# A change to a kernel

A Trainium2 kernel in raw Bass. Each change is traced through the code before it is run; then its result is given, and at the end why.

## The inputs

The reference program's inputs, by name, type and shape:

~~~text
L0_attn_hidden_states: float32 [16, 512, 128]
L0_attn_c_attn_w: float32 [128, 384]
L0_attn_c_attn_b: float32 [384]
L0_attn_c_proj_w: float32 [128, 128]
L0_attn_c_proj_b: float32 [128]
L0_ffn_k0: bool [256, 512]
L0_ffn_k1: bool [512, 512]
L0_ffn_k2: bool [512, 128]
L0_ffn_s0: float32 []
L0_ffn_s1: float32 []
L0_ffn_s2: float32 []
~~~

## The kernel

This version passes the check below.

~~~python
from contextlib import ExitStack
from itertools import zip_longest
import concourse.bass as bass
from concourse import mybir
F32 = mybir.dt.float32
F32R = mybir.dt.float32r
BF16 = mybir.dt.bfloat16
ALU = mybir.AluOpType
ACT = mybir.ActivationFunctionType
AX = mybir.AxisListType
HEADS = 16
FOCUS = 1.6
EPS = 1e-5
NEG = -3.0e38
PLACES = (
    ("xT", 2, (0, 0), (0, 0)),
    ("ffn1_2", -2, (0, 1), (0, 2)),
    ("ffn1_3", -2, (0, 2), (0, 3)),
    ("q", 2, (0, 3), (0, 4)),
    ("k", 2, (0, 4), (0, 5)),
    ("ffn2T", -2, (0, 5), (0, 7)),
    ("v", 1, (0, 7), (0, 8)),
    ("ffn2", -2, (0, 9), (0, 9)),
    ("rowmax1", 0, (1, 0), (1, 1)),
    ("tok_0", -1, (1, 1), (1, 1)),
    ("tok_1", -1, (1, 2), (1, 2)),
    ("attnT", -1, (1, 4), (1, 4)),
    ("proj", -1, (1, 6), (1, 7)),
    ("x1T", -1, (2, 5), (2, 5)),
    ("ffn0_0", -1, (2, 8), (2, 8)),
    ("ffn0_1", -1, (2, 9), (2, 9)),
    ("ffn0_2", -1, (3, 0), (3, 1)),
    ("ffn0_3", -1, (3, 1), (3, 3)),
    ("rowmax0", 1, (3, 3), (3, 4)),
    ("ffn1_0", -1, (3, 6), (3, 7)),
    ("ffn1_1", -1, (3, 8), (3, 9)),
)
PLACES_OF_END = (
    ("ffn1_2", -2, (0, 0), (0, 1)),
    ("tok_0", -1, (0, 8), (0, 8)),
    ("tok_1", -1, (0, 9), (0, 9)),
    ("attnT", -1, (1, 0), (1, 0)),
    ("proj", -1, (1, 1), (1, 1)),
    ("ffn1_3", -2, (1, 2), (1, 2)),
    ("ffn2T", -2, (1, 3), (1, 6)),
    ("x1T", -1, (1, 4), (1, 4)),
    ("ffn0_0", -1, (2, 8), (2, 8)),
    ("ffn0_1", -1, (2, 9), (2, 9)),
    ("ffn2", -2, (3, 0), (3, 1)),
    ("ffn0_2", -1, (3, 0), (3, 1)),
    ("ffn0_3", -1, (3, 1), (3, 3)),
    ("ffn1_0", -1, (3, 6), (3, 7)),
    ("ffn1_1", -1, (3, 8), (3, 9)),
)
BATCH_OF = {what: batch for what, batch, _, _ in PLACES}
FFN2_STEPS = ((0, 5), (0, 5), (0, 6), (0, 6))
FFN2_STEPS_OF_END = ((1, 3), (1, 3), (1, 3), (1, 5))
SPLIT_STEPS = {"x1T": (2, 6), "ffn0_0": (2, 9), "ffn0_1": (3, 0), "ffn0_2": (3, 2), "ffn0_3": (3, 3),
              "ffn1_0": (3, 7), "ffn1_1": (3, 9), "ffn1_2": (0, 3), "ffn1_3": (0, 4)}
LAST_SPLIT_OF_END = (1, 3)
NEGMAX_ROWS = ((3, 5), (1, 2))
LN_STATS = ((1, 8), (2, 1))
LN_VAR = ((1, 9), (2, 2))
LN_STATS_OF_END = ((1, 2), (3, 4))
LN_VAR_OF_END = ((1, 2), (3, 5))
MAX_TWICE = ((0, 1), (0, 3), (0, 5))
MAX_IN_FRONT = len(MAX_TWICE)
MAX_NONE = ((2, 1), (2, 2), (2, 7))
COPIES = tuple((a, c, odd) for a in range(2) for c in range(2) for odd in range(2))
COPIES_OF_POOL = ((0, 0, 1), (0, 1, 1), (1, 0, 1), (1, 1, 0), (1, 1, 1))
POOL_COPIES_FOR = ((0, 0), (0, 1))
COPIES_IN_FRONT = 5
SUM_STEPS = (1, 3, 5, 7)
SUMS_OUT = 8
class At:
    def __init__(self, c):
        self.c = c
    def __add__(self, k):
        return At(self.c + k)
    def times(self, per, plus=0):
        return self.c * per + plus
    def of_parity(self, per, plus=0):
        return self.c // 2 * per + plus
    @property
    def parity(self):
        return self.c % 2
def block_kernel(nc, x, w_qkv, b_qkv, w_proj, b_proj, k0, k1, k2, s0, s1, s2, out):
    B, S, D = x.shape
    H, R = HEADS, D // HEADS
    P = 128
    T = S // P
    F = k0.shape[1]
    FT = F // P
    SCALE = float(R) ** -0.5
    G = 4
    STEPS = 10
    HALF = H // 2
    SLOT, ODD = 16, 25
    MAX_RING = 3
    ROW_TILE, QK_ROWS = 64, 32
    ALL_ROWS = QK_ROWS + 3
    FIRST, LAST = -2, B + 1
    assert (D, H, T, FT, R) == (128, 16, 4, 4, 8)
    def live(b):
        return 0 <= b.c < B
    def kinds(half, odd):
        return [(half, odd, t) for t in range(STEPS)]
    MAX_ORDER = (kinds(0, 1)[:MAX_IN_FRONT] + kinds(0, 0) + kinds(0, 1)[MAX_IN_FRONT:]
                 + kinds(1, 0) + kinds(1, 1))
    def behind_attention(n):
        return n.c == B
    def places(n):
        return PLACES_OF_END if behind_attention(n) else PLACES
    used_before = {FIRST: 0}
    for n in range(FIRST, LAST + 1):
        used_before[n + 1] = used_before[n] + sum(0 <= n + d < B for _, d, _, _ in places(At(n)))
    def use(n, what):
        table = places(n)
        before = [d for _, d, _, _ in table[:[w for w, _, _, _ in table].index(what)]]
        i = used_before[n.c] + sum(0 <= n.c + d < B for d in before)
        return i % 2, i // 2 + 1
    def use_of(b, what):
        return use(b + -BATCH_OF[what], what)
    with ExitStack() as ctx:
        def sb(name, shape, dt=F32):
            return ctx.enter_context(nc.sbuf_tensor(name, shape, dt))
        def sem(name):
            return ctx.enter_context(nc.semaphore(name))
        score_ps = ctx.enter_context(nc.psum_tensor("score_ps", [P, 2, S], F32))
        max_ps = ctx.enter_context(nc.psum_tensor("max_ps", [P, MAX_RING, S], F32))
        av_ps = ctx.enter_context(nc.psum_tensor("av_ps", [P, S], F32))
        bank_ps = ctx.enter_context(nc.psum_tensor("bank_ps", [P, 2, S], F32))
        ident = sb("ident", [P, P])
        ident_bf = sb("ident_bf", [P, P], BF16)
        future = sb("future", [P, S], BF16)
        mult = sb("mult", [P, T, 3])
        minus_half = sb("minus_half", [P, T])
        exp_one = sb("exp_one", [1, 1])
        wv = sb("wv", [P, D])
        wqk = sb("wqk", [P, 2, P])
        wp = sb("wp", [P, D])
        bqk = sb("bqk", [P, 2])
        bv = sb("bv", [P, D])
        bp = sb("bp", [P, D])
        scales = sb("scales", [P, 3])
        scales2 = sb("scales2", [P, 3])
        w0 = sb("w0", [P, F], F32R)
        w1 = sb("w1", [P, FT, F], F32R)
        w2 = sb("w2", [P, FT, D], F32R)
        stack = [sb(f"stack{i}", [P, HALF, 2, S], F32R) for i in range(2)]
        x_in = sb("x_in", [P, T, D])
        x_res = sb("x_res", [P, T, D])
        xT = [sb(f"xT{i}", [P, S]) for i in range(2)]
        parts = [sb(f"parts{i}", [P, 4, S], F32R) for i in range(2)]
        vaug = [sb(f"vaug{i}", [P, T, HALF, ODD + R + 1]) for i in range(2)]
        rowmax = sb("rowmax", [P, 2, T, HALF])
        rowmax_rest = sb("rowmax_rest", [P, 2, T, HALF])
        rowmax_parts = sb("rowmax_parts", [P, 2, T, 2, 3, G], BF16)
        e = [sb(f"e{i}", [P, STEPS, S]) for i in range(2)]
        avT = sb("avT", [P, 2, S])
        recip = sb("recip", [P, 2, 2 * H])
        attn = sb("attn", [P, T, D])
        attnT = sb("attnT", [P, S])
        res1 = sb("res1", [P, T, D])
        stats = sb("stats", [P, T, 6])
        moments = sb("moments", [P, T, 2])
        var_eps = sb("var_eps", [P, 2, T])
        rstd = sb("rstd", [P, 2, T])
        neg_mean = sb("neg_mean", [P, 2, T])
        shift = sb("shift", [P, 2, T])
        full = sb("full", [P, 2, S])
        x1_hi = sb("x1_hi", [P, S], F32R)
        x1_lo = sb("x1_lo", [P, S], F32R)
        rowmaxT = x1_lo[0:3 * HALF, :]
        h_hi = [sb(f"h{i}_hi", [P, FT, S], F32R) for i in range(2)]
        h_lo = [sb(f"h{i}_lo", [P, FT, S], F32R) for i in range(2)]
        res2 = sb("res2", [P, T, D])
        raw0 = e[0][:, 0:2, :].rearrange("p a s -> p (a s)").bitcast(mybir.dt.uint8)[:, 0:2 * F]
        raw1 = e[0][:, 2:4, :].rearrange("p a s -> p (a s)").bitcast(mybir.dt.uint8)[:, 0:FT * F]
        raw2 = e[0][:, 4:5, :].rearrange("p a s -> p (a s)").bitcast(mybir.dt.uint8)[:, 0:FT * D]
        w0_half = e[0][:, 5, :]
        wqk_in = e[1][:, 1, 0:2 * D]
        minus_ones = e[1][0:3, 0, :]
        w_loaded = sem("w_loaded")
        wqk_loaded = sem("wqk_loaded")
        bqk_loaded = sem("bqk_loaded")
        ffn_loaded = sem("ffn_loaded")
        consts_step = sem("consts_step")
        consts_ready = sem("consts_ready")
        ones_in = [sem(f"ones{i}_in") for i in range(2)]
        setup_step = sem("setup_step")
        x_loaded = sem("x_loaded")
        xres_loaded = sem("xres_loaded")
        xres_biased = sem("xres_biased")
        bank_full = [sem(f"bank{i}_full") for i in range(2)]
        bank_free = [sem(f"bank{i}_free") for i in range(2)]
        split_step = sem("split_step")
        stacked = [[sem(f"stacked{i}_half{half}") for half in range(2)] for i in range(2)]
        stacked_by_pool = [[sem(f"stacked{i}_half{half}_by_pool") for half in range(2)] for i in range(2)]
        v_ready = sem("v_ready")
        max_scored = sem("max_scored")
        max_taken = sem("max_taken")
        rowmax_step = sem("rowmax_step")
        rowmax_in = [sem(f"rowmax_in{i}") for i in range(2)]
        scored = sem("scored")
        exped = sem("exped")
        masked = sem("masked")
        summed = sem("summed")
        av_out = sem("av_out")
        recip_ready = sem("recip_ready")
        ln_step = [sem(f"ln{i + 1}_step") for i in range(2)]
        rstd_ready = [sem(f"rstd{i + 1}_ready") for i in range(2)]
        split_ready = sem("split_ready")
        stored = sem("stored")
        x_tok = x.rearrange("b (t p) d -> b p t d", p=P)
        out_tok = out.rearrange("b (t p) d -> b p t d", p=P)
        block = ctx.enter_context(nc.Block())
        def run(iteration):
            for n in range(FIRST, LAST + 1):
                iteration(At(n))
        def wait_stacked(eng, b, half):
            by_pool = [c for c, h in POOL_COPIES_FOR if h == half and c % 2 == b.parity]
            copies = len(COPIES) * (b.c // 2 + 1) - len(COPIES_OF_POOL) * len(by_pool)
            eng.wait_ge(stacked[b.parity][half], 16 * copies)
            if b.c < 2 and by_pool:
                eng.wait_ge(stacked_by_pool[b.parity][half], 16 * len(COPIES_OF_POOL))
        def wait_full(eng, u):
            eng.wait_ge(bank_full[u[0]], u[1])
        def wait_free(eng, u):
            eng.wait_ge(bank_free[u[0]], u[1])
        def max_steps(n, g, t):
            each = [2 if (g_, t_) in MAX_TWICE else 0 if (g_, t_) in MAX_NONE else 1
                    for g_ in range(G) for t_ in range(STEPS)]
            first = sum(each[:STEPS * g + t])
            for i in range(first, first + each[STEPS * g + t]):
                b = n + 1 if i >= STEPS else n
                if live(b):
                    yield b, (i - STEPS) % (G * STEPS)
        def head(g, j):
            return HALF * (g // 2) + 2 * j + g % 2
        def last_batch(b):
            return b.c == B - 1
        def res1_of(b):
            return x_in if last_batch(b) else res1
        def split_by_dve(b, what):
            return last_batch(b) or (behind_attention(b + 2) and what == "ffn1_3")
        def split_step_of(n, what):
            return LAST_SPLIT_OF_END if behind_attention(n) and what == "ffn1_3" else SPLIT_STEPS[what]
        def full_slot(b, k):
            return (b.c * 9 + k) % 2
        def copy(eng, b, half, a, c, odd):
            row = ROW_TILE * odd + R * (2 * a + c)
            col = 64 * half + 32 * odd
            return eng.dma_start(stack[b.parity][row:row + R, G * half:G * half + G, :, :].bitcast(F32),
                                 parts[b.parity][col:col + 32, a:c + 3:c + 2 - a, :].bitcast(F32))
        @block.sync
        def _(sp):
            sp.dma_start(x_in[:], x_tok[0]).then_inc(x_loaded, 16)
            sp.dma_start(wqk_in, w_qkv[:, 0:2 * D]).then_inc(wqk_loaded, 16)
            sp.dma_start(wv[:], w_qkv[:, 2 * D:3 * D]).then_inc(w_loaded, 16)
            sp.dma_start(bv[:], b_qkv[2 * D:3 * D].partition_broadcast(P)).then_inc(w_loaded, 16)
            sp.dma_start(bp[:], b_proj.partition_broadcast(P)).then_inc(w_loaded, 16)
            sp.dma_start(wp[:], w_proj).then_inc(w_loaded, 16)
            sp.dma_start(raw0.rearrange("p (a n) -> p a n", a=2),
                         k0.rearrange("(a p) n -> p a n", p=P)).then_inc(ffn_loaded, 16)
            sp.dma_start(raw1.rearrange("p (a n) -> p a n", a=FT),
                         k1.rearrange("(a p) n -> p a n", p=P)).then_inc(ffn_loaded, 16)
            sp.dma_start(raw2.rearrange("p (a n) -> p a n", a=FT),
                         k2.rearrange("(a p) n -> p a n", p=P)).then_inc(ffn_loaded, 16)
            for i, s in enumerate((s0, s1, s2)):
                sp.dma_start(scales[:, i:i + 1], s.partition_broadcast(P)).then_inc(ffn_loaded, 16)
            sp.wait_ge(consts_ready, 1)
            for i in range(2):
                for odd in range(2):
                    sp.dma_start(stack[i][ROW_TILE * odd + QK_ROWS:ROW_TILE * odd + ALL_ROWS, :, 1, :].bitcast(F32),
                                 minus_ones.unsqueeze(1).broadcast_to([3, HALF, S])).then_inc(ones_in[i], 16)
            def stack_half(b, half, high):
                pool_does = COPIES_OF_POOL if (b.c, half) in POOL_COPIES_FOR else ()
                issued = 0
                for a, c, odd in COPIES:
                    if (a + c == 0) in high and (a, c, odd) not in pool_does:
                        if b.c == 1 and issued == COPIES_IN_FRONT:
                            sp.wait_ge(rowmax_in[half], 32)
                        issued += 1
                        copy(sp, b, half, a, c, odd).then_inc(stacked[b.parity][half], 16)
            def store(b):
                sp.wait_ge(ln_step[1], b.times(4, 4))
                sp.dma_start(out_tok[b.times(1)], res2[:]).then_inc(stored, 16)
            def later_half(n):
                b = n + 1
                if not live(b) or (b.c == 0):
                    return
                sp.wait_ge(split_step, b.times(1, 1))
                if b.c == 1:
                    sp.wait_ge(stacked[b.parity][0], len(COPIES) * 16)
                if live(n + -1):
                    sp.wait_ge(scored, (n + -1).times(G * STEPS, 4 * STEPS))
                stack_half(b, 1, (True, False))
            def earlier_half(n):
                b = n + 2
                if not live(b):
                    return
                if b.c == 0:
                    wait_free(sp, use_of(b, "q"))
                    wait_free(sp, use_of(b, "k"))
                    stack_half(b, 0, (True,))
                    sp.wait_ge(split_step, 1)
                    stack_half(b, 0, (False,))
                    stack_half(b, 1, (True, False))
                    return
                sp.wait_ge(split_step, b.times(1, 1))
                if live(n):
                    sp.wait_ge(scored, n.times(G * STEPS, 2 * STEPS))
                else:
                    sp.wait_ge(stacked_by_pool[0][1], 16 * len(COPIES_OF_POOL))
                stack_half(b, 0, (True, False))
            def iteration(n):
                later_half(n)
                b = n + 3
                if live(b):
                    wait_full(sp, use_of(b + -1, "xT"))
                    sp.dma_start(x_in[:], x_tok[b.times(1)]).then_inc(x_loaded, 16)
                earlier_half(n)
                if live(n + 1):
                    sp.wait_ge(rowmax_in[0], (n + 1).times(32, 32))
                if live(n):
                    if n.c > 0:
                        wait_free(sp, use_of(n + -1, "proj"))
                    sp.dma_start(x_res[:], x_tok[n.times(1)]).then_inc(xres_loaded, 16)
                if live(n + -2):
                    store(n + -2)
            run(iteration)
            sp.wait_ge(stored, 16 * B)
        @block.gpsimd
        def _(pool):
            step = 0
            for t, v in ((ident, 0.0), (ident_bf, 0.0), (future, 0.0), (mult, FOCUS)):
                nc.gpsimd.memset(t[:], v).then_inc(consts_step, 1)
                step += 1
            nc.gpsimd.memset(minus_half[:], -0.5).then_inc(consts_step, 1)
            nc.gpsimd.memset(minus_ones, -1.0).then_inc(consts_step, 1)
            step += 2
            pool.wait_ge(consts_step, step)
            for t in (ident, ident_bf):
                nc.gpsimd.affine_select(out=t[:], in_=t[:], compare_op=ALU.not_equal, fill=1.0, base=0,
                                        pattern=[[-1, P]], channel_multiplier=1).then_inc(consts_step, 1)
            latest = future[:, S - P:S]
            nc.gpsimd.affine_select(out=latest, in_=latest, compare_op=ALU.is_ge, fill=NEG, base=0,
                                    pattern=[[-1, P]], channel_multiplier=1).then_inc(consts_step, 1)
            first_end = max(1, S // 3)
            second_end = max(first_end + 1, 2 * S // 3)
            step += 3
            for h, base, sign in ((0, first_end - 1, -1), (1, -first_end, 1), (2, -second_end, 1),
                                  (1, second_end - 1, -1)):
                pool.wait_ge(consts_step, step)
                nc.gpsimd.affine_select(out=mult[:, :, h:h + 1], in_=mult[:, :, h:h + 1], compare_op=ALU.is_ge,
                                        fill=1.0, base=base, pattern=[[sign * P, T], [0, 1]],
                                        channel_multiplier=sign).then_inc(consts_step, 1)
                step += 1
            pool.wait_ge(consts_step, step)
            nc.gpsimd.memset(recip[:], 1.0).then_inc(consts_ready, 1)
            pool.wait_ge(consts_ready, 1)
            def copies(b, half):
                for a, c, odd in COPIES_OF_POOL:
                    if b.c == 0 and half == 0:
                        if a + c == 0:
                            wait_free(pool, use_of(b, "q"))
                            wait_free(pool, use_of(b, "k"))
                        else:
                            pool.wait_ge(split_step, 1)
                    copy(pool, b, half, a, c, odd).then_inc(stacked_by_pool[b.parity][half], 16)
            def split(b):
                wait_free(pool, use_of(b, "q"))
                wait_free(pool, use_of(b, "k"))
                pt = parts[b.parity]
                nc.gpsimd.tensor_tensor(pt[:, 1:4:2, :], pt[:, 1:4:2, :].bitcast(F32), pt[:, 0:4:2, :].bitcast(F32),
                                        ALU.subtract).then_inc(split_step, 1)
            def mask(n, g, k):
                buf = e[g % 2]
                if k == 0:
                    after, blocks = 4, (buf[:, 0:4, 0:P],)
                elif k == 1:
                    after, blocks = 8, (buf[:, 4:8, 0:P], buf[:, 4:8, 3 * P:S])
                else:
                    halves = buf[:, 8:10, :].rearrange("p h (a c) -> p (h a) c", c=2 * P)
                    after, blocks = 10, (halves[:, :, 0:P],)
                pool.wait_ge(exped, n.times(G * STEPS, STEPS * g + after))
                for ap in blocks:
                    last = nc.gpsimd.affine_select(out=ap, in_=ap, compare_op=ALU.is_ge, fill=0.0, base=0,
                                                   pattern=[[0, 4], [1, P]], channel_multiplier=-1)
                last.then_inc(masked, 1)
            def low_part_by_pool(b, layer, m):
                what, k = f"ffn{layer}_{m}", 1 + FT * layer + m
                hi, whole = h_hi[layer][:, m, :], full[:, full_slot(b, k), :]
                wait_free(pool, use_of(b, what))
                nc.gpsimd.tensor_tensor(h_lo[layer][:, m, :], whole, hi.bitcast(F32),
                                        ALU.subtract).then_inc(split_ready, 1)
            def split_rowmax(b, half):
                m, r = (z[:, half].rearrange("p t (o h) -> p t o h", o=2) for z in (rowmax, rowmax_rest))
                hi, mid, lo = (rowmax_parts[:, half, :, :, i, :] for i in range(3))
                pool.wait_ge(max_taken, b.times(G * STEPS, 2 * STEPS * (half + 1)))
                if b.c > 0:
                    wait_full(pool, use_of(b + -1, f"rowmax{half}"))
                nc.gpsimd.tensor_copy(hi, m).then_inc(rowmax_step, 1)
                pool.wait_ge(rowmax_step, b.times(8, 4 * half + 1))
                nc.gpsimd.tensor_tensor(r, m, hi, ALU.subtract).then_inc(rowmax_step, 1)
                pool.wait_ge(rowmax_step, b.times(8, 4 * half + 2))
                nc.gpsimd.tensor_copy(mid, r).then_inc(rowmax_step, 1)
                pool.wait_ge(rowmax_step, b.times(8, 4 * half + 3))
                nc.gpsimd.tensor_tensor(lo, r, mid, ALU.subtract).then_inc(rowmax_step, 1)
            def normalise_tokens(b, i):
                pool.wait_ge(ln_step[i], b.times(4, 3))
                nc.gpsimd.tensor_tensor(rstd[:, i, :], var_eps[:, i, :], minus_half[:],
                                        ALU.pow).then_inc(rstd_ready[i], 1)
                pool.wait_ge(rstd_ready[i], b.times(2, 1))
                nc.gpsimd.tensor_tensor(shift[:, i, :], neg_mean[:, i, :], rstd[:, i, :],
                                        ALU.mult).then_inc(rstd_ready[i], 1)
                if last_batch(b):
                    return
                pool.wait_ge(rstd_ready[i], b.times(2, 2))
                x = res2 if i else res1_of(b)
                for t in range(T):
                    ins = nc.gpsimd.tensor_scalar(x[:, t, :], x[:, t, :], rstd[:, i, t:t + 1], shift[:, i, t:t + 1],
                                                  ALU.mult, ALU.add)
                ins.then_inc(ln_step[i], 1)
            def iteration(n):
                def low(layer, m):
                    b = n + (-2 if layer and m else -1)
                    if live(b) and not split_by_dve(b, f"ffn{layer}_{m}"):
                        low_part_by_pool(b, layer, m)
                def bias_residual():
                    b = n + -1
                    if live(b):
                        pool.wait_ge(xres_loaded, b.times(16, 16))
                        nc.gpsimd.tensor_tensor(x_res[:], x_res[:], bp[:].unsqueeze(1).broadcast_to([P, T, D]),
                                                ALU.add).then_inc(xres_biased, 1)
                def split_qk():
                    b = n + 2
                    if live(b) and not (b.c == 0):
                        split(b)
                def layernorm_out(i):
                    b = n + (-2 if i else -1)
                    if live(b):
                        normalise_tokens(b, i)
                def masks(g, k):
                    if live(n):
                        mask(n, g, k)
                def rowmaxes(half):
                    b = n + (0 if half else 1)
                    if live(b):
                        split_rowmax(b, half)
                low(1, 1)
                low(1, 2)
                low(1, 3)
                masks(0, 0)
                split_qk()
                masks(0, 1)
                rowmaxes(1)
                masks(0, 2)
                bias_residual()
                masks(1, 0)
                masks(1, 1)
                masks(1, 2)
                layernorm_out(0)
                masks(2, 0)
                layernorm_out(1)
                masks(2, 1)
                low(0, 0)
                masks(2, 2)
                rowmaxes(0)
                low(0, 1)
                low(0, 2)
                low(0, 3)
                masks(3, 0)
                masks(3, 1)
                low(1, 0)
                masks(3, 2)
            copies(At(0), 0)
            copies(At(0), 1)
            pool.wait_ge(w_loaded, 16 * 4)
            run(iteration)
        @block.scalar
        def _(act):
            for i in range(2):
                for half in range(2):
                    start = D * i + 64 * half
                    with nc.allow_non_contiguous_dma(reason="64 words"):
                        nc.scalar.dma_start(bqk[64 * half:64 * half + 64, i:i + 1],
                                     b_qkv[start:start + 64].rearrange("(s o r) -> o r s", o=2, r=R)).then_inc(bqk_loaded, 16)
            act.wait_ge(consts_ready, 1)
            nc.scalar.activation(exp_one[:], ident[0:1, 0:1], ACT.Exp)
            act.wait_ge(bqk_loaded, 16 * 4)
            def take(u, out_ap, func, **kw):
                wait_full(act, u)
                nc.scalar.activation(out_ap, bank_ps[:, u[0], :], func, **kw).then_inc(bank_free[u[0]], 1)
            def exp(n, g, t):
                act.wait_ge(scored, n.times(G * STEPS, STEPS * g + t + 1))
                if n.c == 0 and g == 0 and t == 0:
                    act.wait_ge(setup_step, 9)
                if t == 0 and not (n.c * G + g < 2):
                    act.wait_ge(summed, n.times(G, g - 1))
                nc.scalar.activation(e[g % 2][:, t, :], score_ps[:, t % 2, :], ACT.Exp,
                                     scale=SCALE).then_inc(exped, 1)
            def sums_out(b, pair):
                act.wait_ge(summed, b.times(G, 2 * pair + 2))
                if pair == 0 and b.c > 0:
                    wait_full(act, use_of(b + -1, "tok_1"))
                nc.scalar.activation(avT[:, pair, :], av_ps[:], ACT.Copy).then_inc(av_out, 1)
            def activation_out(b, k, what, func, **kw):
                hi = x1_hi[:] if what == "x1T" else h_hi[int(what[3])][:, int(what[5]), :]
                u = use_of(b, what)
                wait_full(act, u)
                nc.scalar.activation(hi, bank_ps[:, u[0], :], func, **kw)
                if b.c * 9 + k >= 2:
                    act.wait_ge(split_ready, b.times(9, k - 1))
                take(use_of(b, what), full[:, full_slot(b, k), :], func, **kw)
            def rowmax_rows(b, half):
                wait_free(act, use_of(b, f"rowmax{half}"))
                for odd in range(2):
                    row = ROW_TILE * odd
                    nc.scalar.dma_start(stack[b.parity][row + QK_ROWS:row + ALL_ROWS, G * half:G * half + G, 0, :]
                                        .bitcast(F32), rowmaxT[3 * G * odd:3 * G * odd + 3 * G, :].bitcast(F32)
                                        ).then_inc(rowmax_in[half], 16)
            def iteration(n):
                for g in range(G):
                    for t in range(STEPS):
                        if live(n):
                            exp(n, g, t)
                        if (g, t) == NEGMAX_ROWS[0] and live(n + 1):
                            rowmax_rows(n + 1, 0)
                        if (g, t) == NEGMAX_ROWS[1] and live(n):
                            rowmax_rows(n, 1)
                        if t == SUMS_OUT:
                            if g == 0 and live(n + -1):
                                sums_out(n + -1, 1)
                            if g == 2 and live(n):
                                sums_out(n, 0)
                        for what, d, _, step in places(n):
                            b = n + d
                            if step != (g, t) or not live(b):
                                continue
                            if what[:4] == "ffn1":
                                activation_out(b, 5 + int(what[5]), what, ACT.Relu, scale=scales2[:, 1:2])
                            if what == "xT":
                                if live(b + -2):
                                    wait_full(act, use_of(b + -2, "v"))
                                take(use_of(b, what), xT[b.parity][:], ACT.Copy)
                            if what in ("q", "k"):
                                i = "qk".index(what)
                                if i == 0 and b.c > 1:
                                    for half in range(2):
                                        wait_stacked(act, b + -2, half)
                                u = use_of(b, what)
                                wait_full(act, u)
                                nc.scalar.activation(parts[b.parity][:, 2 * i, :], bank_ps[:, u[0], :], ACT.Identity,
                                                     bias=bqk[:, i:i + 1])
                                take(u, parts[b.parity][:, 2 * i + 1, :].bitcast(F32), ACT.Identity,
                                     bias=bqk[:, i:i + 1])
                            if what == "ffn2T":
                                take(use_of(b, what), attnT[:], ACT.Identity, scale=scales2[:, 2:3])
                            if what == "attnT":
                                take(use_of(b, what), attnT[:], ACT.Copy)
                            if what == "x1T":
                                activation_out(b, 0, what, ACT.Copy)
                            if what[:4] == "ffn0":
                                activation_out(b, 1 + int(what[5]), what, ACT.Relu, scale=scales[:, 0:1])
            run(iteration)
        @block.vector
        def _(dve):
            dve.wait_ge(wqk_loaded, 16)
            for i in range(2):
                for half in range(2):
                    cols = slice(D * i + 64 * half, D * i + 64 * half + 64)
                    last = nc.vector.tensor_copy(
                        wqk[:, i, 64 * half:64 * half + 64].rearrange("p (o r s) -> p o r s", o=2, r=R),
                        wqk_in[:, cols].rearrange("p (s o r) -> p o r s", o=2, r=R))
            last.then_inc(setup_step, 1)
            nc.vector.memset(av_ps[:], 0.0).then_inc(setup_step, 1)
            for i in range(2):
                nc.vector.memset(vaug[i][:], 0.0).then_inc(setup_step, 1)
            dve.wait_ge(consts_ready, 1)
            dve.wait_ge(setup_step, 4)
            for i in range(2):
                nc.vector.memset(vaug[i][:, :, :, R:R + 1], 1.0)
                last = nc.vector.memset(vaug[i][:, :, :, ODD + R:ODD + R + 1], 1.0)
            last.then_inc(setup_step, 1)
            dve.wait_ge(setup_step, 5)
            for i in range(2):
                nc.vector.tensor_copy(vaug[i][:, :, 0:2, R:R + 1], mult[:, :, 0:3:2].unsqueeze(3))
                last = nc.vector.tensor_copy(vaug[i][:, :, 0:1, ODD + R:ODD + R + 1], mult[:, :, 1:2].unsqueeze(3))
            last.then_inc(setup_step, 1)
            dve.wait_ge(ffn_loaded, 16 * 6)
            nc.vector.tensor_scalar(scales2[:], scales[:], 2.0, None, ALU.mult).then_inc(setup_step, 1)
            nc.vector.tensor_scalar(w0_half, raw0[:, F:2 * F], -2.0, None, ALU.mult).then_inc(setup_step, 1)
            dve.wait_ge(setup_step, 8)
            nc.vector.scalar_tensor_tensor(w0[:], raw0[:, 0:F], 2.0, w0_half, ALU.mult, ALU.add)
            nc.vector.tensor_scalar(w1[:].rearrange("p a n -> p (a n)"), raw1, 2.0, -1.0, ALU.mult, ALU.add)
            nc.vector.tensor_scalar(w2[:].rearrange("p a n -> p (a n)"), raw2, 2.0, -1.0, ALU.mult,
                                    ALU.add).then_inc(setup_step, 1)
            pt = parts[0]
            wait_free(dve, use_of(At(0), "q"))
            nc.vector.tensor_tensor(pt[:, 1, :], pt[:, 1, :].bitcast(F32), pt[:, 0, :].bitcast(F32), ALU.subtract)
            wait_free(dve, use_of(At(0), "k"))
            nc.vector.tensor_tensor(pt[:, 3, :], pt[:, 3, :].bitcast(F32), pt[:, 2, :].bitcast(F32),
                                    ALU.subtract).then_inc(split_step, 1)
            def take_max(b, i):
                half, odd, t = MAX_ORDER[i]
                buf = max_ps[:, b.times(G * STEPS, i) % MAX_RING, :]
                h = G * odd
                if i % (2 * STEPS) == 0 and b.c > 0:
                    dve.wait_ge(rowmax_step, b.times(8, 4 * half - 4))
                dve.wait_ge(max_scored, b.times(G * STEPS, i + 1))
                def masked_max(qt, i, col):
                    scored_block = buf[:, col:col + P * (qt + 1)]
                    return nc.vector.tensor_tensor_reduce(
                        out=scored_block, in0=scored_block, in1=future[:, P * (T - 1 - qt):S], scale=1.0, scalar=NEG,
                        op0=ALU.add, op1=ALU.max, accum_out=rowmax[:, half, qt, i:i + 1])
                if t < 4:
                    ins = masked_max(3, h + t, 0)
                elif t < 8:
                    masked_max(2, h + t - 4, 0)
                    ins = masked_max(0, h + t - 4, 3 * P)
                else:
                    masked_max(1, h + 2 * (t - 8), 0)
                    ins = masked_max(1, h + 2 * (t - 8) + 1, 2 * P)
                ins.then_inc(max_taken, 1)
            def take_rowmaxT(b, half):
                u = use_of(b, f"rowmax{half}")
                wait_full(dve, u)
                if half:
                    dve.wait_ge(rowmax_in[0], b.times(32, 32))
                elif b.c > 0:
                    dve.wait_ge(rowmax_in[1], b.times(32))
                if not half and live(b + -2):
                    wait_full(dve, use_of(b + -2, "ffn0_3"))
                src = bank_ps[0:3 * HALF, u[0], :].bitcast(BF16)[:, 0:S]
                nc.vector.tensor_copy(rowmaxT, src).then_inc(bank_free[u[0]], 1)
            def take_v(b):
                u = use_of(b, "v")
                wait_full(dve, u)
                va = vaug[b.parity]
                if b.c > 1:
                    dve.wait_ge(summed, b.times(G, -G))
                src = bank_ps[:, u[0], :].rearrange("p (t h o r) -> p t h o r", t=T, o=2, r=R)
                bias = bv[:].rearrange("p (h o r) -> p h o r", o=2, r=R)
                for o in range(2):
                    last = nc.vector.tensor_tensor(
                        va[:, :, :, ODD * o:ODD * o + R], src[:, :, :, o, :],
                        bias[:, :, o, :].unsqueeze(1).broadcast_to([P, T, HALF, R]), ALU.add)
                last.then_inc(bank_free[u[0]], 1)
                wait_free(dve, u)
                nc.vector.tensor_tensor(va[:, :, 0:2, 0:R], va[:, :, 0:2, 0:R],
                                        mult[:, :, 0:3:2].unsqueeze(3).broadcast_to([P, T, 2, R]), ALU.mult)
                nc.vector.tensor_tensor(va[:, :, 0:1, ODD:ODD + R], va[:, :, 0:1, ODD:ODD + R],
                                        mult[:, :, 1:2].unsqueeze(3).broadcast_to([P, T, 1, R]),
                                        ALU.mult).then_inc(v_ready, 1)
            def normalise(b, k):
                u = use_of(b, f"tok_{k}")
                wait_full(dve, u)
                src = bank_ps[:, u[0], :].rearrange("p (h c) -> p h c", c=SLOT)
                nc.vector.reciprocal(recip[:, k, :].unsqueeze(2), src[:, :, R:R + 1]).then_inc(recip_ready, 1)
                dve.wait_ge(recip_ready, b.times(2, k + 1))
                nc.vector.tensor_tensor(attn[:, 2 * k:2 * k + 2, :].rearrange("p t (h r) -> p (t h) r", r=R),
                                        src[:, :, 0:R],
                                        recip[:, k, :].unsqueeze(2).broadcast_to([P, 2 * H, R]),
                                        ALU.mult).then_inc(bank_free[u[0]], 1)
            def layernorm_stats(b, i, src):
                wait_free(dve, use_of(b, "ffn2" if i else "proj"))
                for t in range(T):
                    ins = nc.vector.bn_stats(stats[:, t, :], src[:, t, :])
                ins.then_inc(ln_step[i], 1)
            def layernorm_var(b, i):
                dve.wait_ge(ln_step[i], b.times(4, 1))
                for t in range(T):
                    ins = nc.vector.bn_aggr(moments[:, t, :], stats[:, t, :])
                ins.then_inc(ln_step[i], 1)
                dve.wait_ge(ln_step[i], b.times(4, 2))
                nc.vector.tensor_scalar(neg_mean[:, i, :].unsqueeze(2), moments[:, :, 0:1], -1.0, None, ALU.mult)
                nc.vector.tensor_scalar(var_eps[:, i, :].unsqueeze(2), moments[:, :, 1:2], EPS, None,
                                        ALU.add).then_inc(ln_step[i], 1)
                if last_batch(b):
                    dve.wait_ge(rstd_ready[i], b.times(2, 2))
                    x = res2 if i else res1_of(b)
                    for t in range(T):
                        ins = nc.vector.tensor_scalar(x[:, t, :], x[:, t, :], rstd[:, i, t:t + 1],
                                                      shift[:, i, t:t + 1], ALU.mult, ALU.add)
                    ins.then_inc(ln_step[i], 1)
            def low_part(b, k, hi, lo):
                nc.vector.tensor_tensor(lo, full[:, full_slot(b, k), :], hi.bitcast(F32),
                                        ALU.subtract).then_inc(split_ready, 1)
            def iteration(n):
                for g in range(G):
                    for t in range(STEPS):
                        for b, i in max_steps(n, g, t):
                            take_max(b, i)
                        for what, d, _, step in places(n):
                            b = n + d
                            if step != (g, t) or not live(b):
                                continue
                            if what[:6] == "rowmax":
                                take_rowmaxT(b, int(what[6]))
                            if what == "v":
                                take_v(b)
                            if what[:3] == "tok":
                                normalise(b, int(what[4]))
                            if what == "ffn2":
                                u = use_of(b, what)
                                wait_full(dve, u)
                                if b.c > 0:
                                    dve.wait_ge(stored, b.times(16))
                                nc.vector.tensor_tensor(
                                    res2[:].rearrange("p t d -> p (t d)"), bank_ps[:, u[0], :],
                                    res1_of(b)[:].rearrange("p t d -> p (t d)"), ALU.add).then_inc(bank_free[u[0]], 1)
                            if what == "proj":
                                u = use_of(b, what)
                                wait_full(dve, u)
                                dve.wait_ge(xres_biased, b.times(1, 1))
                                nc.vector.tensor_tensor(res1_of(b)[:].rearrange("p t d -> p (t d)"), bank_ps[:, u[0], :],
                                                        x_res[:].rearrange("p t d -> p (t d)"),
                                                        ALU.add).then_inc(bank_free[u[0]], 1)
                        for what in SPLIT_STEPS:
                            b = n + BATCH_OF[what]
                            if split_step_of(n, what) != (g, t) or not live(b):
                                continue
                            if what == "x1T":
                                wait_free(dve, use_of(b, what))
                                if live(n):
                                    dve.wait_ge(rowmax_in[1], n.times(32, 32))
                                low_part(b, 0, x1_hi[:], x1_lo[:])
                            elif split_by_dve(b, what):
                                layer, m = int(what[3]), int(what[5])
                                wait_free(dve, use_of(b, what))
                                if not last_batch(b):
                                    dve.wait_ge(split_ready, b.times(9, 8))
                                low_part(b, 1 + FT * layer + m, h_hi[layer][:, m, :], h_lo[layer][:, m, :])
                        ln_stats, ln_var = LN_STATS, LN_VAR
                        if behind_attention(n):
                            ln_stats, ln_var = LN_STATS_OF_END, LN_VAR_OF_END
                        if (g, t) == ln_stats[0] and live(n + -1):
                            layernorm_stats(n + -1, 0, res1_of(n + -1))
                        if (g, t) == ln_stats[1] and live(n + -2):
                            layernorm_stats(n + -2, 1, res2)
                        if (g, t) == ln_var[0] and live(n + -1):
                            layernorm_var(n + -1, 0)
                        if (g, t) == ln_var[1] and live(n + -2):
                            layernorm_var(n + -2, 1)
            run(iteration)
        @block.tensor
        def _(pe):
            pe.wait_ge(consts_ready, 1)
            pe.wait_ge(setup_step, 1)
            def claim(u):
                if not (isinstance(u[1], int) and u[1] == 1):
                    pe.wait_ge(bank_free[u[0]], u[1] + -1)
                return bank_ps[:, u[0], :]
            def transposes(u, sources, into=None):
                bank = claim(u)
                for i, src in enumerate(sources):
                    last = nc.tensor.transpose(bank[:, P * i:P * i + P], src, ident[:])
                last.then_inc(bank_full[u[0]], 1)
            def max_scores(b, i):
                half, odd, t = MAX_ORDER[i]
                row = ROW_TILE * odd
                st, out_ap = stack[b.parity], max_ps[:, b.times(G * STEPS, i) % MAX_RING, :]
                if i % (2 * STEPS) == 0:
                    wait_stacked(pe, b, half)
                if b.times(G * STEPS, i) >= MAX_RING:
                    pe.wait_ge(max_taken, b.times(G * STEPS, i + 1 - MAX_RING))
                def part(j, qt, col):
                    width = P * (qt + 1)
                    slot = G * half + j
                    return nc.tensor.matmul(out_ap[:, col:col + width],
                                            st[row:row + QK_ROWS, slot, 0, P * qt:P * qt + P],
                                            st[row:row + QK_ROWS, slot, 1, 0:width], start=True, stop=True)
                if t < 4:
                    last = part(t, 3, 0)
                elif t < 8:
                    part(t - 4, 2, 0)
                    yield
                    last = part(t - 4, 0, 3 * P)
                else:
                    part(2 * (t - 8), 1, 0)
                    yield
                    last = part(2 * (t - 8) + 1, 1, 2 * P)
                last.then_inc(max_scored, 1)
                yield
            def scores(n, g, t):
                st, out_ap = stack[n.parity], score_ps[:, t % 2, :]
                row = ROW_TILE * (g % 2)
                if t == 0 and g == 0 and n.c == 0:
                    pe.wait_ge(ones_in[0], 32)
                    pe.wait_ge(ones_in[1], 32)
                if t == 0 and g % 2 == 0:
                    pe.wait_ge(rowmax_in[g // 2], n.times(32, 32))
                if not (n.c == 0 and g == 0 and t < 2):
                    pe.wait_ge(exped, n.times(G * STEPS, STEPS * g + t - 1))
                def part(j, kt, col):
                    width = S - P * kt
                    slot = G * (g // 2) + j
                    return nc.tensor.matmul(out_ap[:, col:col + width],
                                            st[row:row + ALL_ROWS, slot, 1, P * kt:P * kt + P],
                                            st[row:row + ALL_ROWS, slot, 0, P * kt:S], start=True, stop=True)
                if t < 4:
                    last = part(t, 0, 0)
                elif t < 8:
                    part(t - 4, 1, 0)
                    yield
                    last = part(t - 4, 3, 3 * P)
                else:
                    part(2 * (t - 8), 2, 0)
                    yield
                    last = part(2 * (t - 8) + 1, 2, 2 * P)
                last.then_inc(scored, 1)
                yield
            def in_turn(*programs):
                for _ in zip_longest(*programs):
                    pass
            def sums(b, g, kt, order):
                if order == 0:
                    pe.wait_ge(masked, b.times(3 * G, 3 * g + 1))
                    if g == 0:
                        pe.wait_ge(v_ready, b.times(1, 1))
                    if g % 2 == 0 and not (b.c == 0 and g == 0):
                        pe.wait_ge(av_out, b.times(2, g // 2))
                elif order == 1:
                    pe.wait_ge(masked, b.times(3 * G, 3 * g + 2))
                elif order == 3:
                    pe.wait_ge(masked, b.times(3 * G, 3 * g + 3))
                odd = g % 2
                for j in range(G):
                    if kt == 0:
                        src = e[g % 2][:, j, :]
                    elif kt == 1:
                        src = e[g % 2][:, 4 + j, 0:3 * P]
                    elif kt == 3:
                        src = e[g % 2][:, 4 + j, 3 * P:S]
                    else:
                        src = e[g % 2][:, 8 + j // 2, 2 * P * (j % 2):2 * P * (j % 2) + 2 * P]
                    vals = vaug[b.parity][:, kt, head(g, j) // 2, (R + 1) * odd:(R + 1) * odd + ODD]
                    last = nc.tensor.matmul(av_ps[32 * j:32 * j + ODD, P * kt:S], vals, src,
                                            start=(order == 0 and not odd), stop=(order == 3 and odd == 1))
                if order == 3:
                    last.then_inc(summed, 1)
            def rowmax_transposes(b, half):
                u = use_of(b, f"rowmax{half}")
                pe.wait_ge(rowmax_step, b.times(8, 4 * half + 4))
                bank = claim(u).bitcast(BF16)
                for qt in range(T):
                    last = nc.tensor.transpose(bank[0:3 * HALF, P * qt:P * qt + P],
                                               rowmax_parts[:, half, qt].rearrange("p o c h -> p (o c h)"), ident_bf[:])
                last.then_inc(bank_full[u[0]], 1)
            def token_transposes(b, k):
                if k == 0:
                    pe.wait_ge(av_out, b.times(2, 2))
                transposes(use_of(b, f"tok_{k}"), [avT[:, pair, P * t:P * t + P]
                                                   for t in (2 * k, 2 * k + 1) for pair in range(2)])
            def ffn(b, what, pairs, splits=()):
                u = use_of(b, what)
                bank = claim(u)
                for i, (w, hi, lo) in enumerate(pairs):
                    if splits:
                        pe.wait_ge(split_ready, b.times(9, splits[i]))
                    nc.tensor.matmul(bank, w, hi, start=(i == 0), stop=False)
                    last = nc.tensor.matmul(bank, w, lo, start=False, stop=(i == len(pairs) - 1))
                last.then_inc(bank_full[u[0]], 1)
            def fill(n, g, t):
                b = n + -2
                for k in range(FT):
                    if (g, t) != (FFN2_STEPS_OF_END if behind_attention(n) else FFN2_STEPS)[k] or not live(b):
                        continue
                    u = use_of(b, "ffn2T")
                    pe.wait_ge(split_ready, b.times(9, 6 + k))
                    if k == 0:
                        claim(u)
                    bank = bank_ps[:, u[0], :]
                    nc.tensor.matmul(bank, w2[:, k, :], h_hi[1][:, k, :], start=(k == 0), stop=False)
                    last = nc.tensor.matmul(bank, w2[:, k, :], h_lo[1][:, k, :], start=False, stop=(k == FT - 1))
                    if k == FT - 1:
                        last.then_inc(bank_full[u[0]], 1)
                for what, d, step, _ in places(n):
                    if what != "ffn2T" and step == (g, t) and live(n + d):
                        fill_bank(n + d, what)
            def fill_bank(b, what):
                u = use_of(b, what)
                if what[:6] == "rowmax":
                    rowmax_transposes(b, int(what[6]))
                if what[:4] == "ffn1":
                    m = int(what[5])
                    ffn(b, what, [(w1[:, k, P * m:P * m + P], h_hi[0][:, k, :], h_lo[0][:, k, :])
                                  for k in range(FT)], splits=(2, 3, 4, 5) if m == 0 else ())
                if what == "v":
                    if b.c == 0:
                        pe.wait_ge(w_loaded, 16 * 4)
                    bank = claim(u)
                    wait_free(pe, use_of(b, "xT"))
                    for kt in range(T):
                        last = nc.tensor.matmul(bank[:, P * kt:P * kt + P], xT[b.parity][:, P * kt:P * kt + P],
                                                wv[:], start=True, stop=True)
                    last.then_inc(bank_full[u[0]], 1)
                if what == "xT":
                    pe.wait_ge(x_loaded, b.times(16, 16))
                    transposes(u, [x_in[:, i, :] for i in range(T)])
                if what[:3] == "tok":
                    token_transposes(b, int(what[4]))
                if what in ("q", "k"):
                    bank = claim(u)
                    wait_free(pe, use_of(b, "xT"))
                    nc.tensor.matmul(bank, wqk[:, "qk".index(what), :], xT[b.parity][:],
                                     start=True, stop=True).then_inc(bank_full[u[0]], 1)
                if what == "ffn2":
                    wait_free(pe, use_of(b, "ffn2T"))
                    transposes(u, [attnT[:, P * i:P * i + P] for i in range(T)])
                if what == "attnT":
                    wait_free(pe, use_of(b, "tok_1"))
                    transposes(u, [attn[:, i, :] for i in range(T)])
                if what == "proj":
                    bank = claim(u)
                    wait_free(pe, use_of(b, "attnT"))
                    for i in range(T):
                        last = nc.tensor.matmul(bank[:, P * i:P * i + P], attnT[:, P * i:P * i + P], wp[:],
                                                start=True, stop=True)
                    last.then_inc(bank_full[u[0]], 1)
                if what == "x1T":
                    pe.wait_ge(ln_step[0], b.times(4, 4))
                    transposes(u, [res1_of(b)[:, i, :] for i in range(T)])
                if what[:4] == "ffn0":
                    m = int(what[5])
                    if m == 0 and b.c == 0:
                        pe.wait_ge(setup_step, 9)
                    ffn(b, what, [(w0[:, P * m:P * m + P], x1_hi[:], x1_lo[:])], splits=(1,) if m == 0 else ())
            def iteration(n):
                for g in range(G):
                    for t in range(STEPS):
                        steps = list(max_steps(n, g, t))
                        for b, i in steps[:-1]:
                            in_turn(max_scores(b, i))
                        in_turn(*[max_scores(b, i) for b, i in steps[-1:]], *[scores(n, g, t) for _ in range(live(n))])
                        if t in SUM_STEPS:
                            order = SUM_STEPS.index(t)
                            kt = (0, 1, 3, 2)[order]
                            if g == 0 and live(n + -1):
                                sums(n + -1, 3, kt, order)
                            if g > 0 and live(n):
                                sums(n, g - 1, kt, order)
                        fill(n, g, t)
            run(iteration)
_INS = ["L0_attn_hidden_states", "L0_attn_c_attn_w", "L0_attn_c_attn_b", "L0_attn_c_proj_w", "L0_attn_c_proj_b",
        "L0_ffn_k0", "L0_ffn_k1", "L0_ffn_k2", "L0_ffn_s0", "L0_ffn_s1", "L0_ffn_s2"]
def kernel(**inputs):
    import numpy as _np
    import concourse.bacc as _bacc
    from concourse import mybir as _mybir
    from concourse.bass_utils import run_bass_kernel_spmd as _run
    nc = _bacc.Bacc("TRN2", target_bir_lowering=False, num_devices=1)
    arrays, args = {}, []
    for name in _INS:
        a = _np.ascontiguousarray(inputs[name])
        arrays[f"in_{name}"] = a
        args.append(nc.dram_tensor(f"in_{name}", a.shape, _mybir.dt.from_np(a.dtype), kind="ExternalInput").ap())
    shape = arrays[f"in_{_INS[0]}"].shape
    args.append(nc.dram_tensor("out_x", shape, _mybir.dt.float32, kind="ExternalOutput").ap())
    block_kernel(nc, *args)
    r = _run(nc, [arrays], core_ids=[0])
    return r.results[0]["out_x"]
~~~

## The check

Each version is built for the chip and then run in the instruction-level simulator with its race detector on. The run must end, and the outputs must be finite and agree with the reference within bounds. A version can fail by a data race, a semaphore race, a deadlock, NaN or inf, wrong values, a read of memory that it has not written, or a refusal by the build. The simulator fills memory that was never written with NaN and refuses most reads of bytes that still belong to an earlier tile.

## Change 1, to the kernel above

~~~diff
--- before.py
+++ after.py
@@ -70,7 +70,7 @@
 COPIES_OF_POOL = ((0, 0, 1), (0, 1, 1), (1, 0, 1), (1, 1, 0), (1, 1, 1))
 POOL_COPIES_FOR = ((0, 0), (0, 1))
 COPIES_IN_FRONT = 5
-SUM_STEPS = (1, 3, 5, 7)
+SUM_STEPS = (1, 3, 7, 7)
 SUMS_OUT = 8
 class At:
     def __init__(self, c):
@@ -935,9 +935,9 @@
                         for b, i in steps[:-1]:
                             in_turn(max_scores(b, i))
                         in_turn(*[max_scores(b, i) for b, i in steps[-1:]], *[scores(n, g, t) for _ in range(live(n))])
-                        if t in SUM_STEPS:
-                            order = SUM_STEPS.index(t)
-                            kt = (0, 1, 3, 2)[order]
+                        for order, kt in enumerate((0, 1, 3, 2)):
+                            if SUM_STEPS[order] != t:
+                                continue
                             if g == 0 and live(n + -1):
                                 sums(n + -1, 3, kt, order)
                             if g > 0 and live(n):
~~~

### Trace

1. The diff, hunk by hunk.
 - `SUM_STEPS = (1, 3, 7, 7)`: the third of the four value-sum rounds (order 2) moves from t=5 to t=7. Buffers touched: `e`, `vaug`, `av_ps`. Semaphores nearby: `masked`, `v_ready`, `av_out`, `summed`.
 - The tensor queue's `iteration`: `if t in SUM_STEPS` with `.index(t)` becomes a loop over `enumerate((0, 1, 3, 2))` with a `continue`, followed by the same two calls of `sums`.

2. Does the new loop issue each round once, with the right kt? At t=1 only order 0 (kt 0) matches, and at t=3 only order 1 (kt 1). At t=5 nothing matches. At t=7 order 2 (kt 3) matches, then order 3 (kt 2). `.index(7)` would have returned 2 only and lost order 3, which carries the `summed` increment; the rewritten loop avoids that. The two `if g ...` lines are in the loop body after the `continue`, so they run for each match. `SUM_STEPS` has no other reader, and `order` and `kt` are not used after the loop in `iteration`.

3. Trips by hand.
 - First, n=0, g=1, t=7: `sums(0, 0, 3, 2)` and then `sums(0, 0, 2, 3)`.
 - Middle, n=1, g=0, t=7: `g == 0 and live(n + -1)` gives `sums(0, 3, 3, 2)` and then `sums(0, 3, 2, 3)`; the `g > 0` line is skipped.
 - Last, n=B, g=0: `sums(B-1, 3, ...)` for both orders; n=B is not live, so nothing more. At n=B+1, `live(n + -1)` is false.
 Sixteen rounds per batch remain, in the same order of kt.

4. Are the operands of order 2 ready? It has no wait of its own and reads `e[g % 2][:, 4 + j, 3 * P:S]`. `mask` with k=1 covers `buf[:, 4:8, 3 * P:S]` and increments `masked` as the second of three per group. Order 1 waited for `3 * g + 2` on this same queue at t=3. Is one increment enough for both affine_selects? It sits on the later select over `3 * P:S`, the block read here; the earlier block belongs to order 1, whose wait is unchanged. `v_ready` was waited on at g=0, order 0, earlier in the queue. A later issue only makes these waits older.

5. Can `e` or `vaug` be overwritten before the later read? `exp` at t=0 of group g waits `summed` of `n.times(G, g - 1)`, which is the end of group g-2, the last user of `e[g % 2]`. That increment is attached to the last matmul of order 3, still issued after order 2. The Trainium skill's TensorE page states that matmuls start and complete in program order, so the increment covers order 2. `take_v` waits `summed` at `b.times(G, -G)` before writing `vaug[b.parity]`, which is covered the same way.

6. Does accumulation change? `start=(order == 0 and not odd)` and `stop=(order == 3 and odd == 1)` depend on order and the group's parity alone, not on t. For each j and column the sequence of additions is kt 0, 1, 3, 2, as before. In between now fall the scores and maxes of t=6 and t=7, which write `score_ps` and `max_ps`, and fills, which write `bank_ps`. Each of these is its own bank or banks: S=512 fp32 is 2 KiB, and 2+3+1+2 makes eight. No other start flag lands in the bank of `av_ps`.

7. Could `av_ps` be read too soon? `sums_out` waits `summed` at `2 * pair + 2` at t=8, and order 0 of an even group waits `av_out`. Both stay tied to order 3 and order 0, neither of which moved.

8. Is there a new cycle? Order 2 now sits behind the tensor waits of t=6 and t=7 and the fills of t=5 and t=6: `exped`, `max_taken`, `stacked`, `stacked_by_pool`, `bank_free`, `split_ready`, `ln_step`. Does any of those depend on order 2? It increments nothing. Only `summed`, from order 3, leads out of the sums, and order 3 already stood behind all of those waits. The new queue order adds no dependency into an earlier event. `exped` at t=7 of group g needs `summed` for group g-2 only, incremented in group g-1.

9. Row tiles: the sums contract over all 128 partitions of `e` and `vaug`, into a bank no other matmul uses, so their new neighbours share no bank with them.

10. Weighing: no wait, increment or value changes; four matmuls per group move later within one in-order queue. The riskiest access is the later read of `e[g % 2][:, 4 + j, 3 * P:S]`, and `if order == 3: last.then_inc(summed, 1)`, issued after it, closes it. The forecast is a pass.

Verdict before the run: it passes the check (chance of passing: 96 in 100).

### Result

The version passed the check. It also gave the right result on a Trainium2 chip.

## Why change 1 passed

A near version deadlocked:

~~~text
DeadlockException: Deadlock detected!
simulate(): machine quiescent with 67 timeline(s) still parked — deadlock:
  core 0 I-118: parked on SemWait { wait: SyncWait { sync_type: semaphore, id: 129, ant_name: Some("rowmax_in0"), wait_mode: sem_ge_imm, wait_value: Some(64), wait_reg: None }, receive_overhead_ns: 0 }
  core 0 I-1964: parked on SemWait { wait: SyncWait { sync_type: semaphore, id: 134, ant_name: Some("summed"), wait_mode: sem_ge_imm, wait_value: Some(1), wait_reg: None }, receive_overhead_ns: 8 }
[cut]
~~~

From that version to this one:

~~~diff
--- before.py
+++ after.py
@@ -936,7 +936,7 @@
                             in_turn(max_scores(b, i))
                         in_turn(*[max_scores(b, i) for b, i in steps[-1:]], *[scores(n, g, t) for _ in range(live(n))])
-                        if t in SUM_STEPS:
-                            order = SUM_STEPS.index(t)
-                            kt = (0, 1, 3, 2)[order]
+                        for order, kt in enumerate((0, 1, 3, 2)):
+                            if SUM_STEPS[order] != t:
+                                continue
                             if g == 0 and live(n + -1):
                                 sums(n + -1, 3, kt, order)
~~~

The easiest place to break was the lookup of the round. With `SUM_STEPS = (1, 3, 7, 7)` two rounds share t=7. The replaced line `order = SUM_STEPS.index(t)` yields only 2 for 7, so order 3 is never issued. Order 3 alone reaches `last.then_inc(summed, 1)`.

The enumerate loop with `if SUM_STEPS[order] != t: continue` matches orders 2 and 3 in turn. All sixteen rounds per batch stay, and `summed` still rises once per group.

The near run shows the loss. An instruction is parked on `summed` at 1: likely the Activation queue's `act.wait_ge(summed, n.times(G, g - 1))` at n=0, g=2. The park on `rowmax_in0` at 64 is likely the sync queue's wait at n=0, because `rowmax_rows(1, 0)` comes later on the stuck Activation queue, at g=3, t=5.

Moving order 2 to t=7 is sound in itself. It follows order 1, whose `masked` wait of `3 * g + 2` covers `3 * P:S`, and precedes order 3, whose increment releases `e` and `vaug`. The deciding rules are the code's one-increment-per-group count and the Trainium skill's TensorE statement that matmuls complete in program order.

The trace in hindsight. Step 2 decided it: it saw that `.index(7)` would lose order 3 and the `summed` increment, which is the fault the near run shows. Steps 4, 5 and 8 closed the readiness of the operands, their reuse and a new cycle; the passing run met no deadlock or race there.

To carry over. When a schedule table gains a repeated step, check that the code looking rounds up by step still issues each of them, above all the round that carries the semaphore increment.
